# Start-up of the embedding and CIN pipeline: who prepares the first sample tile, the ScalarE prologue order, and the gate on the first right-side copies

A Trainium2 kernel in raw Bass, reviewed for correctness before it was run.

## The reference

~~~python
import numpy as np
import jax
import jax.numpy as jnp
def _softmax(x, axis=-1):
    return jax.nn.softmax(x, axis=axis)
def _gelu(x):
    return jax.nn.gelu(x, approximate=True)
def _silu(x):
    return jax.nn.silu(x)
def _sigmoid(x):
    return jax.nn.sigmoid(x)
def _layernorm(x, axis=-1, eps=1e-05):
    m = jnp.mean(x, axis=axis, keepdims=True)
    v = jnp.var(x, axis=axis, keepdims=True)
    return (x - m) / jnp.sqrt(v + eps)
def _scatter_add(tgt, idx, src, axis=0):
    return tgt.at[idx].add(src)
def _segment_sum(src, seg, n):
    return jax.ops.segment_sum(src, seg, n)
kernel_name = 'mk_dlrm_tower_d1_rec_r8_994714'
def setup_inputs(seed: int=0):
    np.random.seed(seed)
    _w = jnp.asarray
    def _rec_inputs():
        import jax
        import jax.numpy as jnp
        _tk = jax.random.key(seed)
        dense_ctx = jax.random.normal(jax.random.fold_in(_tk, 190), (1024, 16), jnp.float32)
        ids = jnp.stack([jax.random.randint(jax.random.fold_in(_tk, 200 + f), (1024,), 0, v, jnp.int32) for f, v in enumerate([12500, 125000, 1250, 1250, 125000, 1250, 1000, 12500, 12500, 1000, 1250, 12500, 1250, 12500, 125000, 1250, 12500, 12500, 1000, 1000, 1000, 125000, 1250, 1000, 12500, 125000, 1000, 12500, 125000, 1250, 1250, 125000, 1000, 12500, 125000, 1250, 1250, 1000, 1000])], axis=1)
        tbl_0 = 0.05 * jax.random.normal(jax.random.fold_in(_tk, 500 + 0), (12500, 16), jnp.float32)
        tbl_1 = 0.05 * jax.random.normal(jax.random.fold_in(_tk, 500 + 1), (125000, 16), jnp.float32)
        tbl_2 = 0.05 * jax.random.normal(jax.random.fold_in(_tk, 500 + 2), (1250, 16), jnp.float32)
        tbl_3 = 0.05 * jax.random.normal(jax.random.fold_in(_tk, 500 + 3), (1250, 16), jnp.float32)
        tbl_4 = 0.05 * jax.random.normal(jax.random.fold_in(_tk, 500 + 4), (125000, 16), jnp.float32)
        tbl_5 = 0.05 * jax.random.normal(jax.random.fold_in(_tk, 500 + 5), (1250, 16), jnp.float32)
        tbl_6 = 0.05 * jax.random.normal(jax.random.fold_in(_tk, 500 + 6), (1000, 16), jnp.float32)
        tbl_7 = 0.05 * jax.random.normal(jax.random.fold_in(_tk, 500 + 7), (12500, 16), jnp.float32)
        tbl_8 = 0.05 * jax.random.normal(jax.random.fold_in(_tk, 500 + 8), (12500, 16), jnp.float32)
        tbl_9 = 0.05 * jax.random.normal(jax.random.fold_in(_tk, 500 + 9), (1000, 16), jnp.float32)
        tbl_10 = 0.05 * jax.random.normal(jax.random.fold_in(_tk, 500 + 10), (1250, 16), jnp.float32)
        tbl_11 = 0.05 * jax.random.normal(jax.random.fold_in(_tk, 500 + 11), (12500, 16), jnp.float32)
        tbl_12 = 0.05 * jax.random.normal(jax.random.fold_in(_tk, 500 + 12), (1250, 16), jnp.float32)
        tbl_13 = 0.05 * jax.random.normal(jax.random.fold_in(_tk, 500 + 13), (12500, 16), jnp.float32)
        tbl_14 = 0.05 * jax.random.normal(jax.random.fold_in(_tk, 500 + 14), (125000, 16), jnp.float32)
        tbl_15 = 0.05 * jax.random.normal(jax.random.fold_in(_tk, 500 + 15), (1250, 16), jnp.float32)
        tbl_16 = 0.05 * jax.random.normal(jax.random.fold_in(_tk, 500 + 16), (12500, 16), jnp.float32)
        tbl_17 = 0.05 * jax.random.normal(jax.random.fold_in(_tk, 500 + 17), (12500, 16), jnp.float32)
        tbl_18 = 0.05 * jax.random.normal(jax.random.fold_in(_tk, 500 + 18), (1000, 16), jnp.float32)
        tbl_19 = 0.05 * jax.random.normal(jax.random.fold_in(_tk, 500 + 19), (1000, 16), jnp.float32)
        tbl_20 = 0.05 * jax.random.normal(jax.random.fold_in(_tk, 500 + 20), (1000, 16), jnp.float32)
        tbl_21 = 0.05 * jax.random.normal(jax.random.fold_in(_tk, 500 + 21), (125000, 16), jnp.float32)
        tbl_22 = 0.05 * jax.random.normal(jax.random.fold_in(_tk, 500 + 22), (1250, 16), jnp.float32)
        tbl_23 = 0.05 * jax.random.normal(jax.random.fold_in(_tk, 500 + 23), (1000, 16), jnp.float32)
        tbl_24 = 0.05 * jax.random.normal(jax.random.fold_in(_tk, 500 + 24), (12500, 16), jnp.float32)
        tbl_25 = 0.05 * jax.random.normal(jax.random.fold_in(_tk, 500 + 25), (125000, 16), jnp.float32)
        tbl_26 = 0.05 * jax.random.normal(jax.random.fold_in(_tk, 500 + 26), (1000, 16), jnp.float32)
        tbl_27 = 0.05 * jax.random.normal(jax.random.fold_in(_tk, 500 + 27), (12500, 16), jnp.float32)
        tbl_28 = 0.05 * jax.random.normal(jax.random.fold_in(_tk, 500 + 28), (125000, 16), jnp.float32)
        tbl_29 = 0.05 * jax.random.normal(jax.random.fold_in(_tk, 500 + 29), (1250, 16), jnp.float32)
        tbl_30 = 0.05 * jax.random.normal(jax.random.fold_in(_tk, 500 + 30), (1250, 16), jnp.float32)
        tbl_31 = 0.05 * jax.random.normal(jax.random.fold_in(_tk, 500 + 31), (125000, 16), jnp.float32)
        tbl_32 = 0.05 * jax.random.normal(jax.random.fold_in(_tk, 500 + 32), (1000, 16), jnp.float32)
        tbl_33 = 0.05 * jax.random.normal(jax.random.fold_in(_tk, 500 + 33), (12500, 16), jnp.float32)
        tbl_34 = 0.05 * jax.random.normal(jax.random.fold_in(_tk, 500 + 34), (125000, 16), jnp.float32)
        tbl_35 = 0.05 * jax.random.normal(jax.random.fold_in(_tk, 500 + 35), (1250, 16), jnp.float32)
        tbl_36 = 0.05 * jax.random.normal(jax.random.fold_in(_tk, 500 + 36), (1250, 16), jnp.float32)
        tbl_37 = 0.05 * jax.random.normal(jax.random.fold_in(_tk, 500 + 37), (1000, 16), jnp.float32)
        tbl_38 = 0.05 * jax.random.normal(jax.random.fold_in(_tk, 500 + 38), (1000, 16), jnp.float32)
        _rk = jax.random.fold_in(_tk, 7)
        W_top1 = 0.0606339 * jax.random.normal(jax.random.fold_in(_tk, 801), (272, 512), jnp.float32)
        W_top2 = 0.0441942 * jax.random.normal(jax.random.fold_in(_tk, 802), (512, 256), jnp.float32)
        W_top3 = 0.0625 * jax.random.normal(jax.random.fold_in(_tk, 803), (256, 1), jnp.float32)
        b_top1 = jnp.zeros((512,), jnp.float32)
        b_top2 = jnp.zeros((256,), jnp.float32)
        return (dense_ctx, ids, tbl_0, tbl_1, tbl_2, tbl_3, tbl_4, tbl_5, tbl_6, tbl_7, tbl_8, tbl_9, tbl_10, tbl_11, tbl_12, tbl_13, tbl_14, tbl_15, tbl_16, tbl_17, tbl_18, tbl_19, tbl_20, tbl_21, tbl_22, tbl_23, tbl_24, tbl_25, tbl_26, tbl_27, tbl_28, tbl_29, tbl_30, tbl_31, tbl_32, tbl_33, tbl_34, tbl_35, tbl_36, tbl_37, tbl_38, W_top1, b_top1, W_top2, b_top2, W_top3)
    dense_ctx, ids, tbl_0, tbl_1, tbl_2, tbl_3, tbl_4, tbl_5, tbl_6, tbl_7, tbl_8, tbl_9, tbl_10, tbl_11, tbl_12, tbl_13, tbl_14, tbl_15, tbl_16, tbl_17, tbl_18, tbl_19, tbl_20, tbl_21, tbl_22, tbl_23, tbl_24, tbl_25, tbl_26, tbl_27, tbl_28, tbl_29, tbl_30, tbl_31, tbl_32, tbl_33, tbl_34, tbl_35, tbl_36, tbl_37, tbl_38, W_top1, b_top1, W_top2, b_top2, W_top3 = _rec_inputs()
    def _L0_rec_setup():
        import jax, jax.numpy as jnp
        import numpy as np
        B, F0, D = (256, 39, 16)
        LAYER_SIZES = [128, 128, 128]
        key = jax.random.key(seed)
        ks = jax.random.split(key, 1 + 2 * len(LAYER_SIZES))
        inputs = jax.random.normal(ks[0], (B, F0, D), dtype=jnp.float32)
        out = {'inputs': inputs}
        field_nums = [F0]
        for i, size in enumerate(LAYER_SIZES):
            fk = field_nums[-1]
            fan_in = F0 * fk
            scale = np.sqrt(2.0 / (fan_in + size)).astype(np.float32)
            out[f'w{i}'] = jax.random.normal(ks[1 + 2 * i], (F0, fk, size), dtype=jnp.float32) * scale
            out[f'b{i}'] = jnp.zeros((size,), dtype=jnp.float32)
            field_nums.append(size // 2)
        return out
    _L0_rec_all = _L0_rec_setup()
    _L0_rec_in = {k: v for k, v in _L0_rec_all.items() if k in ('w0', 'w1', 'w2', 'b0', 'b1', 'b2')}
    del _L0_rec_all
    return {'dense_ctx': dense_ctx, 'ids': ids, 'tbl_0': tbl_0, 'tbl_1': tbl_1, 'tbl_2': tbl_2, 'tbl_3': tbl_3, 'tbl_4': tbl_4, 'tbl_5': tbl_5, 'tbl_6': tbl_6, 'tbl_7': tbl_7, 'tbl_8': tbl_8, 'tbl_9': tbl_9, 'tbl_10': tbl_10, 'tbl_11': tbl_11, 'tbl_12': tbl_12, 'tbl_13': tbl_13, 'tbl_14': tbl_14, 'tbl_15': tbl_15, 'tbl_16': tbl_16, 'tbl_17': tbl_17, 'tbl_18': tbl_18, 'tbl_19': tbl_19, 'tbl_20': tbl_20, 'tbl_21': tbl_21, 'tbl_22': tbl_22, 'tbl_23': tbl_23, 'tbl_24': tbl_24, 'tbl_25': tbl_25, 'tbl_26': tbl_26, 'tbl_27': tbl_27, 'tbl_28': tbl_28, 'tbl_29': tbl_29, 'tbl_30': tbl_30, 'tbl_31': tbl_31, 'tbl_32': tbl_32, 'tbl_33': tbl_33, 'tbl_34': tbl_34, 'tbl_35': tbl_35, 'tbl_36': tbl_36, 'tbl_37': tbl_37, 'tbl_38': tbl_38, 'W_top1': W_top1, 'b_top1': b_top1, 'W_top2': W_top2, 'b_top2': b_top2, 'W_top3': W_top3, 'L0_rec_w0': _L0_rec_in['w0'], 'L0_rec_w1': _L0_rec_in['w1'], 'L0_rec_w2': _L0_rec_in['w2'], 'L0_rec_b0': _L0_rec_in['b0'], 'L0_rec_b1': _L0_rec_in['b1'], 'L0_rec_b2': _L0_rec_in['b2']}
def reference(dense_ctx, ids, tbl_0, tbl_1, tbl_2, tbl_3, tbl_4, tbl_5, tbl_6, tbl_7, tbl_8, tbl_9, tbl_10, tbl_11, tbl_12, tbl_13, tbl_14, tbl_15, tbl_16, tbl_17, tbl_18, tbl_19, tbl_20, tbl_21, tbl_22, tbl_23, tbl_24, tbl_25, tbl_26, tbl_27, tbl_28, tbl_29, tbl_30, tbl_31, tbl_32, tbl_33, tbl_34, tbl_35, tbl_36, tbl_37, tbl_38, W_top1, b_top1, W_top2, b_top2, W_top3, L0_rec_w0, L0_rec_w1, L0_rec_w2, L0_rec_b0, L0_rec_b1, L0_rec_b2):
    import jax
    import jax.numpy as jnp
    def _L0_rec_ref(inputs, w0, w1, w2, b0, b1, b2):
        import jax, jax.numpy as jnp
        import numpy as np
        B, F0, D = (256, 39, 16)
        LAYER_SIZES = [128, 128, 128]
        x0 = inputs
        xk = inputs
        params = [(w0, b0), (w1, b1), (w2, b2)]
        n_layers = len(params)
        direct = []
        for idx, (W, b) in enumerate(params):
            z = jnp.einsum('bhd,bkd,hks->bsd', x0, xk, W) + b[None, :, None]
            z = jax.nn.relu(z)
            if idx != n_layers - 1:
                half = z.shape[1] // 2
                xk = z[:, :half, :]
                direct.append(z[:, half:, :])
            else:
                direct.append(z)
        logit = jnp.sum(jnp.concatenate(direct, axis=1), axis=-1)
        return logit
    e = jnp.stack([tbl_0[ids[:, 0]], tbl_1[ids[:, 1]], tbl_2[ids[:, 2]], tbl_3[ids[:, 3]], tbl_4[ids[:, 4]], tbl_5[ids[:, 5]], tbl_6[ids[:, 6]], tbl_7[ids[:, 7]], tbl_8[ids[:, 8]], tbl_9[ids[:, 9]], tbl_10[ids[:, 10]], tbl_11[ids[:, 11]], tbl_12[ids[:, 12]], tbl_13[ids[:, 13]], tbl_14[ids[:, 14]], tbl_15[ids[:, 15]], tbl_16[ids[:, 16]], tbl_17[ids[:, 17]], tbl_18[ids[:, 18]], tbl_19[ids[:, 19]], tbl_20[ids[:, 20]], tbl_21[ids[:, 21]], tbl_22[ids[:, 22]], tbl_23[ids[:, 23]], tbl_24[ids[:, 24]], tbl_25[ids[:, 25]], tbl_26[ids[:, 26]], tbl_27[ids[:, 27]], tbl_28[ids[:, 28]], tbl_29[ids[:, 29]], tbl_30[ids[:, 30]], tbl_31[ids[:, 31]], tbl_32[ids[:, 32]], tbl_33[ids[:, 33]], tbl_34[ids[:, 34]], tbl_35[ids[:, 35]], tbl_36[ids[:, 36]], tbl_37[ids[:, 37]], tbl_38[ids[:, 38]]], axis=1)
    z = _L0_rec_ref(e, L0_rec_w0, L0_rec_w1, L0_rec_w2, L0_rec_b0, L0_rec_b1, L0_rec_b2)
    z = z.reshape(z.shape[0], -1)
    h = jnp.concatenate([z, dense_ctx], axis=1)
    h = jnp.maximum(h @ W_top1 + b_top1, 0.0)
    h = jnp.maximum(h @ W_top2 + b_top2, 0.0)
    y = h @ W_top3
    return y
_drawn_inputs = setup_inputs
def setup_inputs(seed=0):
    import zlib
    import numpy as np
    out = dict(_drawn_inputs(seed))
    spreads = {'b_top1': (0.0, 2.0),
     'b_top2': (0.0, 2.0),
     'L0_rec_b0': (0.0, 0.34),
     'L0_rec_b1': (0.0, 0.534),
     'L0_rec_b2': (0.0, 0.8)}
    factors = {'tbl_0': 8.0,
     'tbl_1': 8.0,
     'tbl_2': 8.0,
     'tbl_3': 8.0,
     'tbl_4': 8.0,
     'tbl_5': 8.0,
     'tbl_6': 8.0,
     'tbl_7': 8.0,
     'tbl_8': 8.0,
     'tbl_9': 8.0,
     'tbl_10': 8.0,
     'tbl_11': 8.0,
     'tbl_12': 8.0,
     'tbl_13': 8.0,
     'tbl_14': 8.0,
     'tbl_15': 8.0,
     'tbl_16': 8.0,
     'tbl_17': 8.0,
     'tbl_18': 8.0,
     'tbl_19': 8.0,
     'tbl_20': 8.0,
     'tbl_21': 8.0,
     'tbl_22': 8.0,
     'tbl_23': 8.0,
     'tbl_24': 8.0,
     'tbl_25': 8.0,
     'tbl_26': 8.0,
     'tbl_27': 8.0,
     'tbl_28': 8.0,
     'tbl_29': 8.0,
     'tbl_30': 8.0,
     'tbl_31': 8.0,
     'tbl_32': 8.0,
     'tbl_33': 8.0,
     'tbl_34': 8.0,
     'tbl_35': 8.0,
     'tbl_36': 8.0,
     'tbl_37': 8.0,
     'tbl_38': 8.0,
     'L0_rec_w0': 8.0,
     'L0_rec_w1': 6.306,
     'L0_rec_w2': 4.787,
     'dense_ctx': 8.0}
    for name, (base, spread) in spreads.items():
        noise = np.random.default_rng([zlib.crc32(name.encode()), seed]).standard_normal(out[name].shape)
        drawn = base * np.exp(spread * noise) if base else spread * noise
        out[name] = jnp.asarray(drawn.astype(out[name].dtype))
    for name, factor in factors.items():
        out[name] = (out[name] * factor).astype(out[name].dtype)
    return out
~~~

## The kernel before

This version read memory that it had not written, or went out of bounds:

~~~text
RuntimeError: Attempt to read data for sbuf tensor rows_sb (id: 20) accessed memory that's partially uninitialized
~~~

~~~python
from contextlib import ExitStack
import numpy as np
import concourse.bass as bass
from concourse import mybir
BATCH, FIELDS, DIM, DENSE = 1024, 39, 16, 16
SIZE = 128
HALF = SIZE // 2
HID1, HID2 = 512, 256
ST = 128
SAMPLE_TILES = BATCH // ST
COLS = 512
CT = ST * DIM // COLS
COLUMN_TILES = SAMPLE_TILES * CT
PARTS = 3
STACK = PARTS * FIELDS
DISTANCES = (FIELDS - 1) // 2
PAIR_BLOCKS = 3
PAIR_ROWS = PAIR_BLOCKS * FIELDS
PAIR_CHUNKS = -(-(DISTANCES + 1) // PAIR_BLOCKS)
PAIR_TAIL = (DISTANCES + 1 - PAIR_BLOCKS * (PAIR_CHUNKS - 1)) * FIELDS
ROWS = FIELDS * HALF
CHUNKS = -(-ROWS // 128)
TAIL = ROWS - 128 * (CHUNKS - 1)
GROUP = 4
GROUPS = CHUNKS // GROUP
SPLIT = {1: (2, 3, 4), 2: (1, 2, 3)}
WHOLE = {la: tuple(g for g in range(GROUPS) if g not in SPLIT[la]) for la in (1, 2)}
PAIR_GROUPS = ((0, 4), (4, PAIR_CHUNKS))
BC_ITEMS = CHUNKS // 2
RING = 4
SPLIT_RING = 2
WORK = [(la, g) for la in (1, 2) for g in range(GROUPS)]
SPLIT_WORK = [x for x in WORK if x[1] in SPLIT[x[0]]]
PER_TILE = {0: len(PAIR_GROUPS), 1: GROUPS, 2: GROUPS}
FIRST_ITEMS = -(-PAIR_CHUNKS // 2)
GATHERS = FIELDS // (CT - 1)
EARLY = 30
assert CT * len(WORK) % RING == 0 and CT * len(SPLIT_WORK) % SPLIT_RING == 0
def buffer_of(work, ring, k, what):
    return (len(work) * k + work.index(what)) % ring
def user_before(work, ring, k, what):
    tile, n = divmod(len(work) * k + work.index(what) - ring, len(work))
    return tile, work[n]
def selections():
    out = [("parts", 0, 0), ("left", 0, 0)] + [("right", 0, i) for i in range(FIRST_ITEMS)]
    out += [("rows", 0, i) for i in range(BC_ITEMS)] + [("left", 1, 0), ("parts", 0, 1)]
    for j in range(COLUMN_TILES):
        here = [("left", j + 2, 0)] + [("rows", j + 1, i) for i in range(BC_ITEMS)]
        out += [x for x in here if 0 <= x[1] < COLUMN_TILES]
        if j > 0 and j % 2 and j // CT + 1 < SAMPLE_TILES:
            out.append(("parts", j // CT + 1, j % CT // 2))
    return out
SELECTIONS = selections()
def build(nc, dense, ids, tables, w0_fwd, w0_rev, w1, w2, w_top1, w_top2, columns, select, select_right, identity, out):
    f32, f32r, bf16, i32 = mybir.dt.float32, mybir.dt.float32r, mybir.dt.bfloat16, mybir.dt.int32
    ACT, ALU = mybir.ActivationFunctionType, mybir.AluOpType
    with ExitStack() as ctx:
        def sb(name, shape, dt=f32):
            return ctx.enter_context(nc.sbuf_tensor(name, shape, dt))
        def ps(name, shape):
            return ctx.enter_context(nc.psum_tensor(name, shape, f32))
        def sem(name):
            return ctx.enter_context(nc.semaphore(name))
        select_sb = sb("select_sb", [STACK, 1 + CHUNKS, 128], bf16)
        identity_sb = sb("identity_sb", [128, 128], bf16)
        w0_sb = sb("w0_sb", [PAIR_ROWS, PAIR_CHUNKS, SIZE])
        w_whole = {la: sb(f"w{la}_whole", [128, len(WHOLE[la]) * GROUP, SIZE]) for la in (1, 2)}
        w_high = {la: sb(f"w{la}_high", [128, len(SPLIT[la]) * GROUP, SIZE], f32r) for la in (1, 2)}
        w_low = {la: sb(f"w{la}_low", [128, len(SPLIT[la]) * GROUP, SIZE], f32r) for la in (1, 2)}
        columns_sb = sb("columns_sb", [128, 3 + HID1 // 128 + 2 * (HID2 // 128)])
        bias_sb = columns_sb[:, 0:3]
        bias_top1_sb = columns_sb[:, 3:3 + HID1 // 128]
        bias_top2_sb = columns_sb[:, 3 + HID1 // 128:3 + HID1 // 128 + HID2 // 128]
        top3_sb = columns_sb[:, 3 + HID1 // 128 + HID2 // 128:]
        top1_sb = sb("top1_sb", [128, 2, HID1])
        top1_dense_sb = sb("top1_dense_sb", [DENSE, HID1])
        top2_sb = sb("top2_sb", [128, HID1 // 128, HID2])
        index_sb = sb("index_sb", [ST, FIELDS], i32)
        rows_sb = sb("rows_sb", [ST, FIELDS, DIM])
        rest_sb = sb("rest_sb", [ST, DIM, FIELDS])
        parts_sb = sb("parts_sb", [ST, DIM, PARTS, FIELDS], bf16)
        stacked = sb("stacked", [STACK, CT, COLS], bf16)
        pair_ops = sb("pair_ops", [128, 1 + PAIR_CHUNKS, COLS])
        x0_rows = sb("x0_rows", [128, CHUNKS, COLS])
        products = sb("products", [128, RING, GROUP, COLS])
        prod_high = sb("prod_high", [128, SPLIT_RING, GROUP, COLS], f32r)
        prod_low = sb("prod_low", [128, SPLIT_RING, GROUP, COLS], f32r)
        direct01 = sb("direct01", [128, 2, COLS])
        direct2 = sb("direct2", [128, 2, COLS])
        running = sb("running", [128, 2, ST])
        features = sb("features", [128, 2, ST])
        dense_sb = sb("dense_sb", [DENSE, ST])
        hidden1 = sb("hidden1", [128, HID1 // 128, ST])
        hidden2 = sb("hidden2", [128, HID2 // 128, ST])
        y_sb = sb("y_sb", [1, BATCH])
        z_ps = ps("z_ps", [128, 3, COLS])
        sel_ps = ps("sel_ps", [128, 2, 2, COLS])
        top_ps = ps("top_ps", [128, COLS])
        s_index = sem("index_loaded")
        s_const = sem("consts_loaded")
        s_w0 = sem("w0_loaded")
        s_wstage = sem("split_weights_loaded")
        s_wwhole = sem("whole_weights_loaded")
        s_top = sem("top_weights_loaded")
        s_bias = sem("biases_loaded")
        s_dense = sem("dense_loaded")
        s_stored = sem("y_stored")
        s_gathered_first = [sem("first_rows_gathered"), sem("rest_of_first_rows_gathered")]
        s_gathered = sem("rows_gathered")
        s_part_early = sem("early_parts_ready")
        s_rest_early = sem("early_rests_ready")
        s_part = sem("parts_ready")
        s_rest = sem("rests_ready")
        s_transposed = sem("parts_transposed")
        s_stacked = sem("stacked_ready")
        s_left_made = sem("left_side_selected")
        s_left = sem("left_side_ready")
        s_bc_made = sem("x0_rows_selected")
        s_bc_ready = sem("x0_rows_ready")
        s_first_made = sem("first_right_sides_selected")
        s_first = sem("first_products_ready")
        s_right = [sem(f"right_sides{g}_copied") for g in range(len(PAIR_GROUPS))]
        s_prod = {la: sem(f"products{la}_ready") for la in (0, 1, 2)}
        s_high = {la: sem(f"high{la}_ready") for la in (1, 2)}
        s_low = {la: sem(f"low{la}_ready") for la in (1, 2)}
        s_used = {la: sem(f"high{la}_used") for la in (1, 2)}
        s_mm = {la: sem(f"group{la}_contracted") for la in (0, 1, 2)}
        s_z = {la: sem(f"z{la}_taken") for la in (0, 1, 2)}
        s_wprep = sem("weights_prepared")
        s_sum = sem("sum_steps")
        s_h1 = sem("hidden1_contracted")
        s_h1r = sem("hidden1_ready")
        s_h2 = sem("hidden2_contracted")
        s_h2r = sem("hidden2_ready")
        s_y = sem("y_contracted")
        s_yr = sem("y_ready")
        def count(per_tile, u, k, more):
            return u * (CT * per_tile) + (per_tile * k + more)
        def number(u):
            return isinstance(u, int)
        def real(u, k):
            return not number(u) or 0 <= CT * u + k < COLUMN_TILES
        def selection_buffer(kind, u, k, i):
            per = 1 if kind == "parts" else CT
            at = 0 if number(u) else 1
            n = SELECTIONS.index((kind, per * at + k, i))
            if n < 2:
                return n % 2, None, 0
            before, tile, item = SELECTIONS[n - 2]
            if before == "parts":
                return n % 2, s_stacked, u * 2 + (2 * (tile - at) + item + 1)
            tile -= CT * at
            if before == "right":
                return n % 2, s_first, item + 1
            if before == "left":
                return n % 2, s_left, count(1, u, tile, 1)
            return n % 2, s_bc_ready, count(BC_ITEMS, u, tile, item + 1)
        def wait(eng, s, value):
            if not isinstance(value, int) or value > 0:
                eng.wait_ge(s, value)
        select_right_sb = products[0:STACK, RING - 1, :, :].rearrange("p g c -> p (g c)").bitcast(bf16)[:, 0:PAIR_CHUNKS * 128].rearrange("p (c m) -> p c m", m=128)
        n_prep = 2 + 4
        n_stage = sum(len(SPLIT[la]) + 2 * (GROUPS - 1 in SPLIT[la]) for la in (1, 2))
        n_whole = sum(len(WHOLE[la]) + 2 * (GROUPS - 1 in WHOLE[la]) for la in (1, 2))
        block = ctx.enter_context(nc.Block())
        @block.sync
        def _(sp):
            ids_v = ids.rearrange("(t p) f -> t p f", p=ST)
            dense_v = dense.rearrange("c (t p) -> t c p", p=ST)
            def rights(u, k):
                if not real(u, k):
                    return
                sp.wait_ge(s_z[0], count(3, u, k - 1, 1))
                for g, (a, b) in enumerate(PAIR_GROUPS):
                    for c in range(a, b):
                        for n in range(PAIR_BLOCKS):
                            block = PAIR_BLOCKS * c + n
                            if block <= DISTANCES:
                                j = (block + 1) % (DISTANCES + 1)
                                sp.dma_start(pair_ops[FIELDS * n:FIELDS * (n + 1), 1 + c, :],
                                             pair_ops[j:j + FIELDS, 0, :]).then_inc(s_right[g], 16)
            def load_index(t):
                sp.dma_start(index_sb[:, :], ids_v[t, :, :]).then_inc(s_index, 16)
            load_index(0)
            sp.dma_start(identity_sb[:, :], identity).then_inc(s_const, 16)
            sp.dma_start(select_sb[:, :, :], select).then_inc(s_const, 16)
            sp.dma_start(select_right_sb, select_right).then_inc(s_const, 16)
            full = PAIR_CHUNKS - 1
            sp.dma_start(w0_sb[:, 0:full, :], w0_fwd[0:full * PAIR_ROWS, :].rearrange("(c p) s -> p c s", p=PAIR_ROWS)).then_inc(s_w0, 16)
            sp.dma_start(w0_sb[0:PAIR_TAIL, full, :], w0_fwd[full * PAIR_ROWS:, :]).then_inc(s_w0, 16)
            rev = products[:, 0, :, :].rearrange("p g c -> p (g c)").rearrange("p (c s) -> p c s", s=SIZE)
            sp.dma_start(rev[0:PAIR_ROWS, 0:full, :], w0_rev[0:full * PAIR_ROWS, :].rearrange("(c p) s -> p c s", p=PAIR_ROWS)).then_inc(s_w0, 16)
            sp.dma_start(rev[0:FIELDS, full, :], w0_rev[full * PAIR_ROWS:, :]).then_inc(s_w0, 16)
            sp.dma_start(columns_sb[:, :], columns).then_inc(s_bias, 16)
            for n, (layer, w) in enumerate(((1, w1), (2, w2))):
                stage = products[:, 1 + n, :, :].rearrange("p g c -> p (g c)").rearrange("p (c s) -> p c s", s=SIZE)
                for groups, dst, done in ((SPLIT[layer], stage, s_wstage), (WHOLE[layer], w_whole[layer], s_wwhole)):
                    for i, g in enumerate(groups):
                        have = GROUP if g < GROUPS - 1 else GROUP - 1
                        row = g * GROUP * 128
                        sp.dma_start(dst[:, i * GROUP:i * GROUP + have, :],
                                     w[row:row + 128 * have, :].rearrange("(c p) s -> p c s", p=128)).then_inc(done, 16)
                        if have < GROUP:
                            for p in (0, HALF):
                                sp.dma_start(dst[p:p + TAIL, i * GROUP + have, :], w[row + 128 * have:, :]).then_inc(done, 16)
            sp.wait_ge(s_gathered_first[0], 16 * EARLY)
            sp.wait_ge(s_gathered_first[1], 16 * (FIELDS - EARLY))
            load_index(1)
            sp.dma_start(top1_sb[0:HALF, 0, :], w_top1[HALF:SIZE, :]).then_inc(s_top, 16)
            sp.dma_start(top1_sb[HALF:SIZE, 0, :], w_top1[0:HALF, :]).then_inc(s_top, 16)
            sp.dma_start(top1_sb[:, 1, :], w_top1[SIZE:2 * SIZE, :]).then_inc(s_top, 16)
            sp.dma_start(top1_dense_sb[:, :], w_top1[2 * SIZE:, :]).then_inc(s_top, 16)
            sp.dma_start(top2_sb[:, :, :], w_top2.rearrange("(m p) n -> p m n", p=128)).then_inc(s_top, 16)
            for k in (1, 2):
                rights(0, k)
            with sp.Fori(0, SAMPLE_TILES - 1) as u:
                for k in range(1, CT + 1):
                    rights(u, k + 2)
                    if k == 1:
                        load_index(u + 2)
                        sp.dma_start(dense_sb[:, :], dense_v[u, :, :]).then_inc(s_dense, 16)
            rights(0, COLUMN_TILES - 1)
            sp.wait_ge(s_h1, SAMPLE_TILES - 1)
            sp.dma_start(dense_sb[:, :], dense_v[SAMPLE_TILES - 1, :, :]).then_inc(s_dense, 16)
            sp.wait_ge(s_yr, SAMPLE_TILES)
            sp.dma_start(out.rearrange("b one -> one b"), y_sb[:, :]).then_inc(s_stored, 16)
            sp.wait_ge(s_stored, 16)
        @block.gpsimd
        def _(pool):
            def gather(fields, done):
                for f in fields:
                    nc.gpsimd.indirect_dma_start(
                        out=rows_sb[:, f, :], out_offset=None, in_=tables[f],
                        in_offset=bass.IndirectOffsetOnAxis(ap=index_sb[:, f:f + 1], axis=0),
                    ).then_inc(done, 16)
            def rest(t, n):
                pool.wait_ge(s_part, t * PARTS + n + 1)
                src = rest_sb[:, :, :] if n else rows_sb[:, :, :].rearrange("p f d -> p d f")
                nc.gpsimd.tensor_tensor(rest_sb[:, :, :], src, parts_sb[:, :, n, :], ALU.subtract).then_inc(s_rest, 1)
            def sums(u, k):
                q = k % CT
                for n, direct in enumerate((direct01, direct2)):
                    if n == 0:
                        pool.wait_ge(s_z[0], count(3, u, k, 3))
                        pool.wait_ge(s_z[1], count(3, u, k, 3))
                    else:
                        pool.wait_ge(s_z[2], count(1, u, k, 1))
                    src = direct[:, k % 2, :]
                    half, whole, run = src[:, 0:COLS // 2], src[:, 0:ST], running[:, n, :]
                    nc.gpsimd.tensor_tensor(half, half, src[:, COLS // 2:COLS], ALU.add).then_inc(s_sum, 1)
                    pool.wait_ge(s_sum, count(6, u, k, 3 * n + 1))
                    if q == 0:
                        nc.gpsimd.tensor_tensor(run, whole, half[:, ST:2 * ST], ALU.add).then_inc(s_sum, 2)
                        continue
                    nc.gpsimd.tensor_tensor(whole, whole, half[:, ST:2 * ST], ALU.add).then_inc(s_sum, 1)
                    pool.wait_ge(s_sum, count(6, u, k, 3 * n + 2))
                    if q < CT - 1:
                        nc.gpsimd.tensor_tensor(run, run, whole, ALU.add).then_inc(s_sum, 1)
                    else:
                        nc.gpsimd.tensor_tensor(features[:, n, :], run, whole, ALU.add).then_inc(s_sum, 1)
            def pair_products(u, k):
                if not real(u, k):
                    return
                for g, (a, b) in enumerate(PAIR_GROUPS):
                    blocks = min(PAIR_BLOCKS * b, DISTANCES + 1) - PAIR_BLOCKS * a
                    pool.wait_ge(s_right[g], count(16 * blocks, u, k, 0))
                    left = pair_ops[0:PAIR_ROWS, 0:1, :].broadcast_to([PAIR_ROWS, b - a, COLS])
                    right = pair_ops[0:PAIR_ROWS, 1 + a:1 + b, :]
                    nc.gpsimd.tensor_tensor(right, left, right, ALU.mult).then_inc(s_prod[0], 1)
            pool.wait_ge(s_index, 16)
            gather(range(EARLY), s_gathered_first[0])
            gather(range(EARLY, FIELDS), s_gathered_first[1])
            pool.wait_ge(s_index, 2 * 16)
            pool.wait_ge(s_part, PARTS)
            gather(range(2 * GATHERS), s_gathered)
            pair_products(0, 1)
            gather(range(2 * GATHERS, FIELDS), s_gathered)
            with pool.Fori(0, SAMPLE_TILES - 1) as u:
                for k in range(1, CT + 1):
                    pair_products(u, k + 1)
                    if k == 1:
                        rest(u + 1, 0)
                    sums(u, k - 1)
                    if k == 1:
                        rest(u + 1, 1)
                        pool.wait_ge(s_index, (u + 3) * 16)
                        pool.wait_ge(s_part, (u + 2) * PARTS)
                    else:
                        gather(range((k - 2) * GATHERS, (k - 1) * GATHERS), s_gathered)
            for k in range(COLUMN_TILES - CT + 1, COLUMN_TILES + 1):
                pair_products(0, k + 1)
                sums(0, k - 1)
            pool.wait_ge(s_gathered, 16 * FIELDS * SAMPLE_TILES)
        @block.tensor
        def _(pe):
            def transposes(u, t, h):
                buffer, taken, value = selection_buffer("parts", u, t, h)
                pe.wait_ge(s_part, (u + t) * PARTS + PARTS)
                if taken is not None:
                    pe.wait_ge(taken, value)
                dst = sel_ps[:, buffer, 0, :].bitcast(bf16)
                for d in range(DIM // 2):
                    last = nc.tensor.transpose(
                        dst[0:STACK, d * ST:(d + 1) * ST],
                        parts_sb[:, h * (DIM // 2) + d, :, :].rearrange("p s f -> p (s f)"), identity_sb[:, :])
                last.then_inc(s_transposed, 1)
            def select_left(u, k):
                if not real(u, k):
                    return
                buffer, taken, value = selection_buffer("left", u, k, 0)
                if taken is not None:
                    pe.wait_ge(taken, value)
                if k % 2 == 0:
                    pe.wait_ge(s_stacked, u * 2 + (k // 2 + 1))
                nc.tensor.matmul(sel_ps[:, buffer, 0, :], select_sb[:, 0, :], stacked[:, k % CT, :],
                                 start=True, stop=True).then_inc(s_left_made, 1)
            def select_rows(u, k, i):
                if not real(u, k):
                    return
                buffer, taken, value = selection_buffer("rows", u, k, i)
                pe.wait_ge(taken, value)
                for n in range(2):
                    last = nc.tensor.matmul(sel_ps[:, buffer, n, :], select_sb[:, 1 + 2 * i + n, :],
                                            stacked[:, k % CT, :], start=True, stop=True)
                last.then_inc(s_bc_made, 1)
            def contract(u, k, layer, g):
                if not real(u, k):
                    return
                z = z_ps[:, layer, :]
                if g == 0:
                    wait(pe, s_z[layer], count({0: 3, 1: 3, 2: 1}[layer], u, k, 0))
                    if layer < 2:
                        wait(pe, s_prod[layer + 1], count(GROUPS, u, k, 0))
                if layer == 0:
                    if number(u) and CT * u + k == 0:
                        pe.wait_ge(s_first, -(-PAIR_GROUPS[g][1] // 2))
                    else:
                        pe.wait_ge(s_prod[0], count(PER_TILE[0], u, k - 1, g + 1))
                    for c in range(*PAIR_GROUPS[g]):
                        rows = PAIR_ROWS if c < PAIR_CHUNKS - 1 else PAIR_TAIL
                        last = nc.tensor.matmul(z, w0_sb[0:rows, c, :], pair_ops[0:rows, 1 + c, :],
                                                start=(c == 0), stop=(c == PAIR_CHUNKS - 1))
                elif g in WHOLE[layer]:
                    buffer = buffer_of(WORK, RING, k, (layer, g))
                    pe.wait_ge(s_prod[layer], count(GROUPS, u, k, g + 1))
                    for n in range(GROUP):
                        c = GROUP * g + n
                        rows = 128 if c < CHUNKS - 1 else TAIL
                        last = nc.tensor.matmul(z, w_whole[layer][0:rows, WHOLE[layer].index(g) * GROUP + n, :],
                                                products[0:rows, buffer, n, :],
                                                start=(c == 0), stop=(c == CHUNKS - 1))
                else:
                    i = SPLIT[layer].index(g)
                    buffer = buffer_of(SPLIT_WORK, SPLIT_RING, k, (layer, g))
                    rows = [128 if GROUP * g + n < CHUNKS - 1 else TAIL for n in range(GROUP)]
                    pe.wait_ge(s_high[layer], count(len(SPLIT[layer]), u, k, i + 1))
                    for n, p in enumerate(rows):
                        c = i * GROUP + n
                        high = prod_high[0:p, buffer, n, :]
                        nc.tensor.matmul(z, w_high[layer][0:p, c, :], high, start=(g == 0 and n == 0), stop=False)
                        last = nc.tensor.matmul(z, w_low[layer][0:p, c, :], high, start=False, stop=False)
                    last.then_inc(s_used[layer], 1)
                    pe.wait_ge(s_low[layer], count(len(SPLIT[layer]), u, k, i + 1))
                    for n, p in enumerate(rows):
                        last = nc.tensor.matmul(z, w_high[layer][0:p, i * GROUP + n, :], prod_low[0:p, buffer, n, :],
                                                start=False, stop=(g == GROUPS - 1 and n == GROUP - 1))
                last.then_inc(s_mm[layer], 1)
            def mlp1(t):
                pe.wait_ge(s_sum, t * (6 * CT) + 6 * CT)
                pe.wait_ge(s_dense, t * 16 + 16)
                for m in range(HID1 // 128):
                    cols = slice(m * 128, (m + 1) * 128)
                    nc.tensor.matmul(top_ps[:, cols], top1_sb[:, 0, cols], features[:, 0, :], start=True, stop=False)
                    nc.tensor.matmul(top_ps[:, cols], top1_sb[:, 1, cols], features[:, 1, :], start=False, stop=False)
                    last = nc.tensor.matmul(top_ps[:, cols], top1_dense_sb[:, cols], dense_sb[:, :], start=False, stop=True)
                last.then_inc(s_h1, 1)
            def mlp2(t):
                pe.wait_ge(s_h1r, t * (HID1 // 128) + HID1 // 128)
                for m in range(HID2 // 128):
                    cols = slice(m * 128, (m + 1) * 128)
                    for c in range(HID1 // 128):
                        last = nc.tensor.matmul(top_ps[:, cols], top2_sb[:, c, cols], hidden1[:, c, :],
                                                start=(c == 0), stop=(c == HID1 // 128 - 1))
                last.then_inc(s_h2, 1)
            def mlp3(t):
                pe.wait_ge(s_h2r, t * (HID2 // 128) + HID2 // 128)
                for c in range(HID2 // 128):
                    last = nc.tensor.matmul(top_ps[0:1, 0:ST], top3_sb[:, c:c + 1], hidden2[:, c, :],
                                            start=(c == 0), stop=(c == HID2 // 128 - 1))
                last.then_inc(s_y, 1)
            def mlp(u, k, layer):
                if k % CT == 0 and k > 0:
                    layer(u + (k // CT - 1))
            def period(u, k):
                for g in (0, 1, 2):
                    contract(u, k, 1, g)
                select_left(u, k + 2)
                contract(u, k, 1, 3)
                contract(u, k, 1, 4)
                select_rows(u, k + 1, 0)
                select_rows(u, k + 1, 1)
                contract(u, k + 1, 0, 0)
                contract(u, k + 1, 0, 1)
                mlp(u, k, mlp1)
                contract(u, k, 2, 0)
                select_rows(u, k + 1, 2)
                contract(u, k, 2, 1)
                select_rows(u, k + 1, 3)
                select_rows(u, k + 1, 4)
                mlp(u, k, mlp2)
                contract(u, k, 2, 2)
                select_rows(u, k + 1, 5)
                select_rows(u, k + 1, 6)
                contract(u, k, 2, 3)
                select_rows(u, k + 1, 7)
                mlp(u, k, mlp3)
                contract(u, k, 2, 4)
                select_rows(u, k + 1, 8)
                select_rows(u, k + 1, 9)
                if k > 0 and k % 2 and k // CT + 1 < SAMPLE_TILES:
                    transposes(u, k // CT + 1, k % CT // 2)
            def select_first(i):
                buffer, taken, value = selection_buffer("right", 0, 0, i)
                pe.wait_ge(taken, value)
                for n, c in enumerate(range(2 * i, min(2 * i + 2, PAIR_CHUNKS))):
                    last = nc.tensor.matmul(sel_ps[:, buffer, n, :], select_right_sb[:, c, :], stacked[:, 0, :], start=True, stop=True)
                last.then_inc(s_first_made, 1)
            pe.wait_ge(s_const, 3 * 16)
            transposes(0, 0, 0)
            select_left(0, 0)
            for i in range(FIRST_ITEMS):
                select_first(i)
            pe.wait_ge(s_wprep, 2)
            select_rows(0, 0, 0)
            contract(0, 0, 0, 0)
            for i in (1, 2, 3):
                select_rows(0, 0, i)
            contract(0, 0, 0, 1)
            for i in range(4, BC_ITEMS):
                select_rows(0, 0, i)
            select_left(0, 1)
            transposes(0, 0, 1)
            pe.wait_ge(s_wprep, n_prep)
            pe.wait_ge(s_wwhole, n_whole * 16)
            period(0, 0)
            pe.wait_ge(s_top, 5 * 16)
            with pe.Fori(0, SAMPLE_TILES - 1) as u:
                for k in range(1, CT + 1):
                    period(u, k)
            for k in range(COLUMN_TILES - CT + 1, COLUMN_TILES):
                period(0, k)
            mlp1(SAMPLE_TILES - 1)
            mlp2(SAMPLE_TILES - 1)
            mlp3(SAMPLE_TILES - 1)
        @block.vector
        def _(dve):
            def product(u, k, layer, g):
                tile, (la, gb) = user_before(WORK, RING, k, (layer, g))
                if gb in WHOLE[la]:
                    wait(dve, s_mm[la], count(GROUPS, u, tile, gb + 1))
                else:
                    wait(dve, s_low[la], count(len(SPLIT[la]), u, tile, SPLIT[la].index(gb) + 1))
                if layer == 1:
                    dve.wait_ge(s_bc_ready, count(BC_ITEMS, u, k, 2 * g + 2))
                if g == 0:
                    dve.wait_ge(s_z[layer - 1], count(3, u, k, 3))
                xk = z_ps[:, layer - 1:layer, :].broadcast_to([128, GROUP, COLS])
                nc.vector.tensor_tensor(products[:, buffer_of(WORK, RING, k, (layer, g)), :, :],
                                        x0_rows[:, GROUP * g:GROUP * (g + 1), :], xk, ALU.mult).then_inc(s_prod[layer], 1)
            def low(u, k, layer, g):
                buffer = buffer_of(SPLIT_WORK, SPLIT_RING, k, (layer, g))
                tile, (la, gb) = user_before(SPLIT_WORK, SPLIT_RING, k, (layer, g))
                wait(dve, s_mm[la], count(GROUPS, u, tile, gb + 1))
                dve.wait_ge(s_high[layer], count(len(SPLIT[layer]), u, k, SPLIT[layer].index(g) + 1))
                nc.vector.tensor_tensor(prod_low[:, buffer, :, :], products[:, buffer_of(WORK, RING, k, (layer, g)), :, :],
                                        prod_high[:, buffer, :, :].bitcast(f32), ALU.subtract).then_inc(s_low[layer], 1)
            def period(u, k):
                for g in (0, 1, 2, 3):
                    product(u, k, 1, g)
                low(u, k, 1, 2)
                product(u, k, 1, 4)
                low(u, k, 1, 3)
                low(u, k, 1, 4)
                for g in (0, 1, 2):
                    product(u, k, 2, g)
                low(u, k, 2, 1)
                product(u, k, 2, 3)
                low(u, k, 2, 2)
                low(u, k, 2, 3)
                product(u, k, 2, 4)
            def split_first(fields, gathered, value, part_done, rest_done):
                dve.wait_ge(gathered, value)
                for n in range(PARTS):
                    src = rows_sb[:, fields, :].rearrange("p f d -> p d f") if n == 0 else rest_sb[:, :, fields]
                    if n > 0:
                        dve.wait_ge(rest_done, n)
                    nc.vector.tensor_copy(parts_sb[:, :, n, fields], src).then_inc(part_done, 1)
                    if n < PARTS - 1:
                        dve.wait_ge(part_done, n + 1)
                        nc.vector.tensor_tensor(rest_sb[:, :, fields], src, parts_sb[:, :, n, fields], ALU.subtract).then_inc(rest_done, 1)
            full = PAIR_CHUNKS - 1
            rev = products[:, 0, :, :].rearrange("p g c -> p (g c)").rearrange("p (c s) -> p c s", s=SIZE)
            dve.wait_ge(s_w0, 4 * 16)
            nc.vector.tensor_tensor(w0_sb[:, 0:full, :], w0_sb[:, 0:full, :], rev[0:PAIR_ROWS, 0:full, :], ALU.add).then_inc(s_wprep, 1)
            nc.vector.tensor_tensor(w0_sb[0:FIELDS, full, :], w0_sb[0:FIELDS, full, :], rev[0:FIELDS, full, :], ALU.add).then_inc(s_wprep, 1)
            dve.wait_ge(s_wstage, n_stage * 16)
            for n, layer in enumerate((1, 2)):
                stage = products[:, 1 + n, :, :].rearrange("p g c -> p (g c)").rearrange("p (c s) -> p c s", s=SIZE)[:, 0:len(SPLIT[layer]) * GROUP, :]
                nc.vector.tensor_copy(w_high[layer][:, :, :], stage).then_inc(s_wprep, 1)
                dve.wait_ge(s_wprep, 2 + 2 * n + 1)
                nc.vector.tensor_tensor(w_low[layer][:, :, :], stage, w_high[layer][:, :, :].bitcast(f32), ALU.subtract).then_inc(s_wprep, 1)
            dve.wait_ge(s_wprep, n_prep)
            split_first(slice(0, EARLY), s_gathered_first[0], 16 * EARLY, s_part_early, s_rest_early)
            split_first(slice(EARLY, FIELDS), s_gathered_first[1], 16 * (FIELDS - EARLY), s_part, s_rest)
            for i in range(FIRST_ITEMS):
                n = min(2, PAIR_CHUNKS - 2 * i)
                buffer, _, _ = selection_buffer("right", 0, 0, i)
                dve.wait_ge(s_left, 1)
                dve.wait_ge(s_first_made, i + 1)
                nc.vector.tensor_tensor(pair_ops[0:PAIR_ROWS, 1 + 2 * i:1 + 2 * i + n, :], sel_ps[0:PAIR_ROWS, buffer, 0:n, :],
                                        pair_ops[0:PAIR_ROWS, 0:1, :].broadcast_to([PAIR_ROWS, n, COLS]), ALU.mult).then_inc(s_first, 1)
            period(0, 0)
            with dve.Fori(0, SAMPLE_TILES - 1) as u:
                for k in range(1, CT + 1):
                    period(u, k)
            for k in range(COLUMN_TILES - CT + 1, COLUMN_TILES):
                period(0, k)
        @block.scalar
        def _(act):
            def part(t, n):
                if n == 0:
                    act.wait_ge(s_gathered, t * (16 * FIELDS))
                    act.wait_ge(s_transposed, t * 2)
                    src = rows_sb[:, :, :].rearrange("p f d -> p d f")
                else:
                    act.wait_ge(s_rest, t * (PARTS - 1) + n)
                    src = rest_sb[:, :, :]
                nc.scalar.activation(parts_sb[:, :, n, :], src, ACT.Copy).then_inc(s_part, 1)
            def take_transposed(u, t, h):
                buffer, _, _ = selection_buffer("parts", u, t, h)
                act.wait_ge(s_transposed, (u + t) * 2 + h + 1)
                nc.scalar.activation(stacked[:, 2 * h:2 * h + 2, :].rearrange("p q c -> p (q c)"),
                                     sel_ps[:, buffer, 0, :].bitcast(bf16)[0:STACK, :], ACT.Copy).then_inc(s_stacked, 1)
            def take_left(u, k):
                if not real(u, k):
                    return
                buffer, _, _ = selection_buffer("left", u, k, 0)
                act.wait_ge(s_left_made, count(1, u, k, 1))
                if number(u) and CT * u + k == 1:
                    act.wait_ge(s_first, FIRST_ITEMS)
                else:
                    wait(act, s_prod[0], count(PER_TILE[0], u, k - 1, 0))
                nc.scalar.activation(pair_ops[:, 0, :], sel_ps[:, buffer, 0, :], ACT.Copy).then_inc(s_left, 1)
            def take_rows(u, k, i):
                if not real(u, k):
                    return
                buffer, _, _ = selection_buffer("rows", u, k, i)
                act.wait_ge(s_bc_made, count(BC_ITEMS, u, k, i + 1))
                if i % 2 == 0:
                    wait(act, s_prod[2], count(GROUPS, u, k - 1, i // 2 + 1))
                nc.scalar.activation(x0_rows[:, 2 * i:2 * i + 2, :], sel_ps[:, buffer, :, :], ACT.Copy).then_inc(s_bc_ready, 1)
            def high(u, k, layer, g):
                tile, (la, gb) = user_before(SPLIT_WORK, SPLIT_RING, k, (layer, g))
                wait(act, s_used[la], count(len(SPLIT[la]), u, tile, SPLIT[la].index(gb) + 1))
                act.wait_ge(s_prod[layer], count(GROUPS, u, k, g + 1))
                nc.scalar.activation(prod_high[:, buffer_of(SPLIT_WORK, SPLIT_RING, k, (layer, g)), :, :],
                                     products[:, buffer_of(WORK, RING, k, (layer, g)), :, :], ACT.Copy).then_inc(s_high[layer], 1)
            def relu(dst, src, bias, done):
                nc.scalar.activation(dst, src, ACT.Relu, bias=bias).then_inc(done, 1)
            def take_z(u, k, layer):
                if not real(u, k):
                    return
                act.wait_ge(s_mm[layer], count(PER_TILE[layer], u, k, PER_TILE[layer]))
                z, bias = z_ps[:, layer, :], bias_sb[:, layer:layer + 1]
                summed = k - 2 if number(u) or k >= 2 else k - 1
                if layer < 2:
                    dst = direct01[HALF:SIZE, k % 2, :] if layer == 0 else direct01[0:HALF, k % 2, :]
                    wait(act, s_sum, count(6, u, summed, 3))
                    relu(dst, z[HALF:SIZE, :], bias[HALF:SIZE, :], s_z[layer])
                    act.wait_ge(s_z[layer], count(3, u, k, 1))
                    relu(z[HALF:SIZE, :], z[0:HALF, :], bias[0:HALF, :], s_z[layer])
                    act.wait_ge(s_z[layer], count(3, u, k, 2))
                    relu(z[0:HALF, :], z[0:HALF, :], bias[0:HALF, :], s_z[layer])
                else:
                    wait(act, s_sum, count(6, u, summed, 6))
                    relu(direct2[:, k % 2, :], z, bias, s_z[2])
            def mlp_relu1(t):
                act.wait_ge(s_h1, t + 1)
                for m in range(HID1 // 128):
                    relu(hidden1[:, m, :], top_ps[:, m * 128:(m + 1) * 128], bias_top1_sb[:, m:m + 1], s_h1r)
            def mlp_relu2(t):
                act.wait_ge(s_h2, t + 1)
                for m in range(HID2 // 128):
                    relu(hidden2[:, m, :], top_ps[:, m * 128:(m + 1) * 128], bias_top2_sb[:, m:m + 1], s_h2r)
            def mlp_out(t):
                act.wait_ge(s_y, t + 1)
                nc.scalar.activation(y_sb[:, bass.ds(t * ST, ST)], top_ps[0:1, 0:ST], ACT.Copy).then_inc(s_yr, 1)
            def mlp(u, k, step):
                if k % CT == 0 and k > 0:
                    step(u + (k // CT - 1))
            def next_part(u, k, n):
                if k > 0 and k % CT == 1 and k // CT + 1 < SAMPLE_TILES:
                    part(u + (k // CT + 1), n)
            def period(u, k):
                if real(u, k):
                    for g in (2, 3, 4):
                        high(u, k, 1, g)
                next_part(u, k, 0)
                take_left(u, k + 2)
                take_z(u, k, 1)
                take_rows(u, k + 1, 0)
                take_rows(u, k + 1, 1)
                next_part(u, k, 1)
                if real(u, k):
                    high(u, k, 2, 1)
                take_z(u, k + 1, 0)
                mlp(u, k, mlp_relu1)
                if real(u, k):
                    high(u, k, 2, 2)
                take_rows(u, k + 1, 2)
                next_part(u, k, 2)
                if real(u, k):
                    high(u, k, 2, 3)
                take_rows(u, k + 1, 3)
                take_rows(u, k + 1, 4)
                mlp(u, k, mlp_relu2)
                for i in (5, 6, 7):
                    take_rows(u, k + 1, i)
                mlp(u, k, mlp_out)
                take_z(u, k, 2)
                take_rows(u, k + 1, 8)
                take_rows(u, k + 1, 9)
                if k > 0 and k % 2 and k // CT + 1 < SAMPLE_TILES:
                    take_transposed(u, k // CT + 1, k % CT // 2)
            act.wait_ge(s_bias, 16)
            for n in range(PARTS):
                part(0, n)
            take_transposed(0, 0, 0)
            take_transposed(0, 0, 1)
            take_left(0, 0)
            period(0, -1)
            period(0, 0)
            with act.Fori(0, SAMPLE_TILES - 1) as u:
                for k in range(1, CT + 1):
                    period(u, k)
            for k in range(COLUMN_TILES - CT + 1, COLUMN_TILES):
                period(0, k)
            mlp_relu1(SAMPLE_TILES - 1)
            mlp_relu2(SAMPLE_TILES - 1)
            mlp_out(SAMPLE_TILES - 1)
def pair_order():
    h = np.tile(np.arange(FIELDS), DISTANCES + 1)
    j = np.repeat(np.append(np.arange(1, DISTANCES + 1), 0), FIELDS)
    return h, (h + j) % FIELDS
def selection(want):
    return (np.arange(STACK)[:, None, None] % FIELDS == want[None]).astype(np.float32)
def wanted_rows():
    want = np.full((1 + CHUNKS, 128), -1)
    want[0, :PAIR_ROWS] = np.tile(np.arange(FIELDS), PAIR_BLOCKS)
    want[1:] = np.minimum(np.arange(CHUNKS * 128) // HALF, FIELDS - 1).reshape(CHUNKS, 128)
    return want
def wanted_right():
    want = np.full((PAIR_CHUNKS, 128), -1)
    right = np.append(pair_order()[1], np.full(PAIR_ROWS * PAIR_CHUNKS - (DISTANCES + 1) * FIELDS, -1))
    want[:, :PAIR_ROWS] = right.reshape(PAIR_CHUNKS, PAIR_ROWS)
    return want
def kernel(**inputs):
    import ml_dtypes
    import concourse.bacc as bacc
    from concourse.bass_utils import run_bass_kernel_spmd
    a = {name: np.ascontiguousarray(x) for name, x in inputs.items()}
    left, right = pair_order()
    w0 = a["L0_rec_w0"]
    arrays = {
        "dense": np.ascontiguousarray(a["dense_ctx"].T),
        "ids": np.concatenate([a["ids"], np.zeros((ST, FIELDS), a["ids"].dtype)]),
        "w0_fwd": w0[left, right],
        "w0_rev": w0[right, left][:DISTANCES * FIELDS],
        "w1": a["L0_rec_w1"].reshape(ROWS, SIZE),
        "w2": a["L0_rec_w2"].reshape(ROWS, SIZE),
        "w_top1": a["W_top1"], "w_top2": a["W_top2"],
        "columns": np.concatenate([a[n].reshape(-1, 128) for n in ("L0_rec_b0", "L0_rec_b1", "L0_rec_b2", "b_top1", "b_top2", "W_top3")]).T,
        "select": selection(wanted_rows()).astype(ml_dtypes.bfloat16),
        "select_right": selection(wanted_right()).astype(ml_dtypes.bfloat16),
        "identity": np.eye(128, dtype=ml_dtypes.bfloat16),
    }
    for f in range(FIELDS):
        arrays[f"tbl_{f}"] = a[f"tbl_{f}"]
    arrays = {f"in_{name}": np.ascontiguousarray(x) for name, x in arrays.items()}
    nc = bacc.Bacc("TRN2", target_bir_lowering=False, num_devices=1)
    ap = {name[3:]: nc.dram_tensor(name, x.shape, mybir.dt.from_np(x.dtype), kind="ExternalInput").ap()
          for name, x in arrays.items()}
    out = nc.dram_tensor("out_y", (BATCH, 1), mybir.dt.float32, kind="ExternalOutput").ap()
    build(nc, tables=[ap.pop(f"tbl_{f}") for f in range(FIELDS)], out=out, **ap)
    r = run_bass_kernel_spmd(nc, [arrays], core_ids=[0])
    return r.results[0]["out_y"]
~~~

## The change

The first sample tile is split into bf16 parts by VectorE, directly from the two gather batches, so ScalarE no longer prepares it. ScalarE's prologue now drains the selection buffers in the order in which TensorE fills them: first transpose, left side 0, the `x0` rows with the first `z` in between, left side 1, second transpose. Since left side 1 now follows the first `z`, the copies for column tile 1 wait directly for that left side and for the two layer-0 contractions of tile 0. From `period(0, 0)` on, the schedule is unchanged.

~~~diff
--- before.py
+++ after.py
@@ -169,9 +169,13 @@
             dense_v = dense.rearrange("c (t p) -> t c p", p=ST)
             def rights(u, k):
                 if not real(u, k):
                     return
-                sp.wait_ge(s_z[0], count(3, u, k - 1, 1))
+                if number(u) and CT * u + k == 1:
+                    sp.wait_ge(s_left, 2)
+                    sp.wait_ge(s_mm[0], PER_TILE[0])
+                else:
+                    sp.wait_ge(s_z[0], count(3, u, k - 1, 1))
                 for g, (a, b) in enumerate(PAIR_GROUPS):
                     for c in range(a, b):
                         for n in range(PAIR_BLOCKS):
                             block = PAIR_BLOCKS * c + n
@@ -632,14 +636,17 @@
                 take_rows(u, k + 1, 9)
                 if k > 0 and k % 2 and k // CT + 1 < SAMPLE_TILES:
                     take_transposed(u, k // CT + 1, k % CT // 2)
             act.wait_ge(s_bias, 16)
-            for n in range(PARTS):
-                part(0, n)
             take_transposed(0, 0, 0)
+            take_left(0, 0)
+            for i in range(6):
+                take_rows(0, 0, i)
+            take_z(0, 0, 0)
+            for i in range(6, BC_ITEMS):
+                take_rows(0, 0, i)
+            take_left(0, 1)
             take_transposed(0, 0, 1)
-            take_left(0, 0)
-            period(0, -1)
             period(0, 0)
             with act.Fori(0, SAMPLE_TILES - 1) as u:
                 for k in range(1, CT + 1):
                     period(u, k)
~~~

## The check

The check is the build for the chip, then a run in the instruction-level simulator with its race detector on. The run must end, and the outputs must be finite and agree with the reference within bounds. The ways it can end:

A. it passes
B. a data race: two accesses to the same memory (SBUF, PSUM or DRAM) that nothing orders, a PSUM bank conflict among them
C. a semaphore race: a wait that different increments can meet, or an increment or clear that is not ordered with a wait and can change what the wait sees
D. deadlock or hang: instructions wait on each other for ever, whether the build finds the cycle, the simulator stops, or the run times out
E. NaN or inf turns up in an output or on the way
F. wrong values: finite, but they differ from the reference by more than the check allows
G. a read of memory that was never written or still holds another tile's data, or an access out of bounds
H. the build refuses the kernel: no space, an operand or instruction that the hardware rules do not allow, or a check of the builder such as low-precision accumulation
I. the chip stops the program with an error

## The review, before the run

The change covers the prologue only, so the main questions are whether it drains in TensorE's order and whether later code relied on the old order.

**`rows_sb`, `parts_sb`, `rest_sb`.** With `part(0, n)` gone from ScalarE, the first reader of `rows_sb` is `split_first`. It waits for 16*30 on the early gathers and 16*9 on the others.
- The second split raises `s_part` to 3 and `s_rest` to 2, the values that tile 1 expects.
- The tile-1 gathers overwrite `rows_sb` only after `pool.wait_ge(s_part, PARTS)`.
- `part(1, 0)` waits for 624 on `s_gathered`, so ScalarE's increments of `s_part` follow VectorE's three.
- Nobody waits for `s_part_early` to reach 3. The early third part reaches TensorE through later VectorE increments of `s_part`, which relies on the engine's in-order completion.

**Selection buffers.** `SELECTIONS` starts with parts 0, left 0, rights at n=2..5, rows at n=6..15, left 1 at n=16 and parts(0,1) at n=17.
- TensorE's waits are `s_stacked` 1, `s_left` 1, `s_first` 1 to 4, then `s_bc_ready` 1 to 8. Left 1 waits for 9 and parts(0,1) for 10.
- ScalarE consumes in that order. Its `take_z(0, 0, 0)` after row 5 needs `s_mm[0]` at 2, which TensorE reaches after issuing row 3. Rows 6 and 7 need only rows 4 and 5 taken, so there is no cycle.
- `select_left(0, 2)` waits for `s_left` 2 and `s_stacked` 2, both reached before `period(0, 0)`. One sample tile adds 46 selections, an even number, so buffer parity holds in the loops.

**`pair_ops`.** Left 1 overwrites left 0 only after `act.wait_ge(s_first, FIRST_ITEMS)`.
- `rights(0, 1)` now waits for `s_left` 2 (source ready) and `s_mm[0]` 2 (old right sides read). The old `s_z[0]` wait would not cover left 1 in the new order.
- Rows 78..116 of the last chunk get no copy. The first VectorE product writes zeros there, so GpSimd's multiply reads defined data, ordered through `s_first`, `s_mm[0]`, SP and `s_right`.
- `rights(0, 2)` needs `s_z[0]` at 4. That comes after left 2, because row selection (1,1) waits for `s_left` 3 before layer 0 of tile 1.
- Left 2 waits for `s_prod[0]` 2. GpSimd supplies it from 12 and 8 copies, 192 and 128 on the two `s_right` semaphores.

**`products` as staging.** Buffers 0 to 2 are free after `dve.wait_ge(s_wprep, n_prep)`, where 2+4 increments match 6. Buffer 3 holds `select_right_sb`. VectorE passes `s_first_made` 4 before `product(0, 0, 1, 3)` overwrites it.

**First pass of the loops.** ScalarE's `part(1, 0)` precedes `take_left(u, 3)`; GpSimd runs `pair_products(0, 2)`, `rest(1, 0)`, `sums(0)`, `rest(1, 1)`. Each waits only for earlier work. `load_index(u + 2)` follows `s_z[0]` at 7, which follows the complete tile-1 gather. Rights cover 1..31, sums 0..31 (192 steps), and indices 0..8, with padded ids for the ninth.

**PSUM.** `z_ps`, `sel_ps` and `top_ps` take 3+4+1 banks. As the Trainium skill's page "PSUM — Partial Sum Buffer" states, two engines may not be in one bank and quadrant at once. In the prologue each hand-over of a bank has its own semaphore wait.

**Capacity and rules.** SBUF is about 206,000 bytes per partition, below the roughly 208 KiB usable. No instruction form is new, and the previous version already reached simulation.

**Numerics.** Three bf16 parts keep nearly all fp32 bits. Selection by 0/1 matrices adds them in fp32. The swapped halves of `W_top1` match `direct01`, and 39 fields give 19 distances plus the diagonal.

**Least trusted place:** the hand-over of the early split's third part, ordered only by in-order VectorE completion. The same assumption lies behind each partial-count wait on one engine's semaphore, such as `s_prod` or `s_bc_ready`. The VectorE and TensorE start-up code may also never have run to its end, since the previous run stopped at ScalarE's `rows_sb` read.

Chances: A 77%, B 7%, C 3%, D 4%, E 1%, F 4%, G 2%, H 1%, I 1%.

Forecast: A

## The result

The version passed the check.

## Why

**The read that stopped the version before.** Its message names `rows_sb` but not the instruction. ScalarE ran `part(0, 0)`, whose `act.wait_ge(s_gathered, t * (16 * FIELDS))` is a wait for 0 when `t` is 0. The first tile's gathers raise `s_gathered_first`, not `s_gathered`, so no wait tied that read to them.

VectorE's `split_first` waits for 16 × 30 = 480 and 16 × 9 = 144 on the two gather semaphores. GpSimd's `rest` serves later tiles. `part(0, 0)` was therefore the only unguarded reader, and it is gone. The next `part` on ScalarE is for tile 1 and waits for 624.

**The counts on `s_part`.** `split_first` on the second field range leaves `s_part` at 3 and `s_rest` at 2. Tile 1 expects exactly that: `rest(u + 1, 0)` waits for 4, and `part(1, 1)` waits for `s_rest` at 3. Had ScalarE's three parts stayed behind a proper gather wait, `s_part` would have had two producers for tile 0 and run to 6, and tile 1's waits could have passed early. This was not run.

**The order of the drain.** TensorE's prologue order is parts 0, left 0, four rights, ten rows, left 1, second transpose. ScalarE now drains its share in that order. The old order had two cycles, neither reached in a run.
- ScalarE would stand at `take_transposed(0, 0, 1)`, ahead of `take_left(0, 0)`. TensorE would stand at `select_first(1)`, ahead of `transposes(0, 0, 1)`. ScalarE would wait for `s_transposed` 2, and TensorE for `s_left` 1.
- With `take_transposed(0, 0, 1)` moved behind `period(0, -1)`, that period would still place `take_left(0, 1)` ahead of `take_rows(0, 0, 0)`. TensorE would stand at `select_rows(0, 0, 2)`, ahead of `select_left(0, 1)`. ScalarE would wait for `s_left_made` 2, and TensorE for `s_bc_ready` 1.

In the new order, `take_z(0, 0, 0)` comes after row 5. TensorE issues `contract(0, 0, 0, 1)` after row 3, and row 3 needs only `s_bc_ready` 2. No cycle arises.

**The gate on the first right sides.** Elsewhere, the first `s_z[0]` increment of tile k−1 also means that left k is ready, because ScalarE's `period` runs `take_left(u, k + 2)` before `take_z(u, k + 1, 0)`. The new prologue runs `take_z(0, 0, 0)` before `take_left(0, 1)`, so that implication fails once, for tile 1.

The new branch replaces it with `sp.wait_ge(s_left, 2)` and `sp.wait_ge(s_mm[0], PER_TILE[0])`. The first says that the source is written; the second says that both contractions have read the old right sides. With the old wait of 1 on `s_z[0]`, SP could have copied left 0, or raced ScalarE's write of left 1. This was not run.

**The tail rows.** Twenty blocks fill six chunks and 78 rows of the seventh. Rows 78..116 are never copied, but VectorE's first product writes zeros there before GpSimd reads them.

**What the evidence does not settle.** The three edits were run together, so the pass does not show what each one does alone. The failing run ended at the `rows_sb` read, so it says nothing about the old order or gate. Those explanations rest on counting through the code.

## On a chip

By the code, the early field range's third part is covered only by increments on later VectorE instructions, since nothing waits for `s_part_early` to reach 3. The Trainium skill's page "VectorE: DVE Perf Modes" warns that in-order issue does not by itself make written data visible to the next instruction of that engine; no chip run is shown that tests the hand-over to TensorE.

## The review in hindsight

The forecast was right. Two steps decided it: setting `SELECTIONS` against ScalarE's new prologue with the actual semaphore values, and seeing that "The old `s_z[0]` wait would not cover left 1 in the new order". The second explains why a reordering on ScalarE needed an edit on SP.

The review also ruled out a cycle at the early `take_z(0, 0, 0)` by placing it against row 3 on TensorE. It followed `s_part` through to tile 1.

For `rights(0, 2)` it argued through row selection (1,1) and `s_left` 3. That holds, but a shorter proof was at hand: ScalarE's own `period` has `take_left(u, k + 2)` before `take_z(u, k + 1, 0)`.

It did not work out that the old prologue order would have jammed as well, which would have shown that removing `part(0, n)` alone was not enough. Its least trusted place, in-order completion on VectorE, raised nothing in the simulator.

## What to carry to other kernels

Evaluate each wait at its first trip: a target that works out to 0 guards nothing, and a first load that signals another semaphore leaves its reader open. When two steps on one engine change places, look on the other engines for waits that used one step as proof of the other. Where two engines share a small ring of buffers, list the fill order and the drain order side by side and check the semaphore value at every reuse.
